# A change to a kernel

A Trainium2 kernel in Tile for eight cores. Each change is traced through the code before it is run; then its result is given, and at the end why.

## The inputs

From the reference program:

~~~python
kernel_name = 'mk_seq_preln_d1_jaxref_r8_267e6a'
~~~

The reference program's inputs, by name, type and shape, before any split over the cores:

~~~text
L0_attn_x: bfloat16 [32, 256, 128]
L0_attn_Wz: bfloat16 [128, 128]
L0_attn_bz: bfloat16 [128]
L0_attn_Wh: bfloat16 [128, 128]
L0_attn_bh: bfloat16 [128]
L0_ffn_ln_g: bfloat16 [128]
L0_ffn_ln_b: bfloat16 [128]
L0_ffn_abel_w: bfloat16 [128, 128]
L0_ffn_abel_b: bfloat16 [128]
L0_ffn_gate_w_moe: bfloat16 [128, 8]
L0_ffn_gate_b_moe: bfloat16 [8]
L0_ffn_w1: bfloat16 [8, 128, 512]
L0_ffn_b1: bfloat16 [8, 512]
L0_ffn_w2: bfloat16 [8, 512, 128]
L0_ffn_b2: bfloat16 [8, 128]
L0_ffn_gens: bfloat16 [3, 128, 128]
L0_ffn_mix_w: bfloat16 [256, 1]
L0_ffn_mix_b: bfloat16 [1]
~~~

## The kernel

This version passes the check below. Parts that the changes do not touch are left out, as marked.

~~~python
import concourse.bass as bass
import concourse.tile as tile
from concourse import mybir
from concourse.replica_groups import get_cc_xor_peer_info
F32 = mybir.dt.float32
BF16 = mybir.dt.bfloat16
U32 = mybir.dt.uint32
I32 = mybir.dt.int32
ET = mybir.EngineType
ENG = [ET.PE, ET.Activation, ET.DVE, ET.Pool, ET.SP]
AF = mybir.ActivationFunctionType
OP = mybir.AluOpType
EPS = 1e-5
NB = 4
TICK, TICK0 = 3.4133, 1.587
LEAD = 0.3
LIM = 4.0
NT = 3
C = 64
def input_shard_spec():
    return {"L0_attn_x": (("core_a", "core_b", "hbm"), None, None)}
PRIO = {}
LAT = {("PE", "PE"): 0.0, ("PE", "ACT"): 0.197, ("PE", "DVE"): 0.196, ("DVE", "DVE"): 0.127, ("DVE", "ACT"): 0.128, ("DVE", "PE"): 0.165,
       ("DVE", "Pool"): 0.155, ("Pool", "DVE"): 0.07, ("Pool", "Pool"): 0.095, ("Pool", "ACT"): 0.08, ("Pool", "PE"): 0.12,
       ("ACT", "DVE"): 0.152, ("ACT", "PE"): 0.17, ("ACT", "Pool"): 0.15, ("ACT", "ACT"): 0.1}
class Plan:
    def __init__(self, slots, ready, free):
        self.ops, self.writer, self.slots = [], {}, slots
        self.ready, self.free = ready, free
    def op(self, eng, dur, fn, r=(), w=(), pr=0, alloc=None, rel=None, lat=0.0, alt=(), seq=()):
        deps = []
        for k in r:
            deps.append(self.writer[k] if k in self.writer else float(self.ready[k]))
        seq = [self.writer[k] for k in seq]
        alloc, rel = [(v,) if isinstance(v, str) else tuple(v or ()) for v in (alloc, rel)]
        if w:
            pr = PRIO.get(w[0], pr)
        o = dict(eng=eng, dur=dur, name=w[0] if w else "", fn=fn, opts=[(eng, dur, fn), *alt], deps=deps, seq=seq, pr=(pr, len(self.ops)), alloc=alloc, rel=rel, lat=lat)
        self.ops.append(o)
        for k in w:
            self.writer[k] = o
        return o
    def order(self):
        free = dict(self.free)
        slots = {k: [0.0] * n for k, n in self.slots.items()}
        left, users, ready, done = {}, {}, [], []
        ops = [o for o in self.ops if o["pr"][0] < 60]
        for o in ops:
            ds = [d for d in o["deps"] + o["seq"] if isinstance(d, dict)]
            left[id(o)] = len(ds)
            o["t0"] = max([0.0] + [d for d in o["deps"] if isinstance(d, float)])
            o["at"] = [o["t0"]] * len(o["opts"])
            for d in ds:
                users.setdefault(id(d), []).append(o)
            if not ds:
                ready.append(o)
        rate, cols = [1.2, 1.2], [0.0, 2000.0]
        while ready:
            best, cand = None, []
            for o in ready:
                if not all(slots[k] for k in o["alloc"]):
                    continue
                ts = max((min(slots[k]) for k in o["alloc"]), default=0.0)
                end = None
                for k, (eng, dur, fn) in enumerate(o["opts"]):
                    t = max(ts, free[eng], o["at"][k])
                    if end is None or t + dur < end - 1e-9:
                        end, st, pick = t + dur, t, k
                cand.append((st, pick, o))
                if best is None or st < best:
                    best, be = st, o["opts"][pick][0]
            assert best is not None, "no operation can start"
            t, pick, o = min((c for c in cand if c[0] <= best + 0.03 and c[2]["opts"][c[1]][0] == be), key=lambda c: c[2]["pr"])
            o["eng"], dur, o["fn"] = o["opts"][pick]
            if be == "PE":
                k = int((t - TICK0) // TICK)
                while len(rate) <= k + 1:
                    m = len(rate) - 1
                    rate.append(1.2 if cols[m] < 3150 else 2.4 if rate[m] == 1.2 else 1.95)
                    cols.append(0.0)
                cols[k + 1] += 1950 * dur
                dur *= 1.95 / rate[k + 1]
            o["start"], o["end"] = t, t + dur
# ... lines 84 to 89 left out
            done.append(o)
            for u in users.get(id(o), ()):
                left[id(u)] -= 1
                for k, (eng, _, _) in enumerate(u["opts"]):
                    u["at"][k] = max(u["at"][k], o["end"] + o["lat"] + (LAT.get((be, eng), 0.15) if o in u["deps"] else 0.0))
                if not left[id(u)]:
                    ready.append(u)
        assert len(done) == len(ops), "an operation waits for itself"
        return sorted(done, key=lambda o: o["start"])
def kernel(tc, ins, outs):
    nc = tc.nc
# ... lines 101 to 103 left out
    with (
        tc.sbuf_pool(name="const", bufs=1) as cp,
        tc.sbuf_pool(name="work", bufs=2) as wp,
        tc.tile_pool(name="scratch", bufs=1, space=bass.MemoryType.DRAM) as dp,
# ... lines 108 to 111 left out
    ):
        nc.scalar.preload_act_table_set("gelu_and_others")
        xt = [cp.tile([128, 2, 128], BF16, name=f"x{b}") for b in range(NB)]
        xv = [x_in[b].rearrange("(p j) d -> p j d", j=2) for b in range(NB)]
        wzr = cp.tile([128, 128], BF16, name="wzr")
        whr = cp.tile([128, 128], BF16, name="whr")
        gens = cp.tile([128, 3, 128], BF16, name="gens")
        awg = cp.tile([128, 136], BF16, name="awg")
        bzr = cp.tile([1, 128], BF16, name="bzr")
        bias = cp.tile([128, 136], BF16, name="bias")
        rows = cp.tile([5, 128], BF16, name="rows")
        b1r = cp.tile([8, 512], BF16, name="b1r")
        hmb = cp.tile([128, 1], BF16, name="hmb")
        b2z = cp.tile([128, 2, 128], BF16, name="b2z")
        w1a, w2a = cp.tile([128, 8, 512], BF16, name="w1a"), cp.tile([128, 8, 512], BF16, name="w2a")
        w1 = [w1a[:, 4 * q:4 * q + 4, :] for q in range(2)]
        w2 = [w2a[:, 4 * q:4 * q + 4, :].rearrange("p e (c d) -> p e c d", c=4) for q in range(2)]
        ones_f = cp.tile([128, 128], F32, name="ones_f")
        ident = cp.tile([128, 128], BF16, name="ident")
        mhalf = cp.tile([128, 4], F32, name="mhalf")
        ones = cp.tile([128, 128], BF16, name="ones")
        half = cp.tile([128, 256], BF16, name="half")
        kw = [cp.tile([128, 128], BF16, name=f"kw{h}") for h in range(2)]
        umat = cp.tile([128, 128], BF16, name="umat")
        iota8 = cp.tile([128, 8], F32, name="iota8")
        iotac = cp.tile([128, C], BF16, name="iotac")
        sidx = cp.tile([128, 1], F32, name="sidx")
# ... lines 139 to 144 left out
        nc.vector.memset(half[:], 0.5)
        nc.gpsimd.affine_select(out=ident[:], in_=ones_f[:], pattern=[[-1, 128]], base=0,
                                channel_multiplier=1, compare_op=OP.is_equal, fill=0.0)
        cI = cp.tile([128, NT, 128], BF16, name="cI")
        mTx = [cp.tile([128, 2, 2, 128], BF16, name=f"mTx{h}") for h in range(2)]
# ... lines 150 to 168 left out
        warm = psh.tile([128, 512], F32, tag="h", name="warm")
# ... lines 170 to 183 left out
        K = Plan(dict(t0=1, z0=1, t1=1, z1=1, h=2, y=2, hh=4), ready, eng0)
        D = {}
        V, S, G, T = nc.vector, nc.scalar, nc.gpsimd, nc.tensor
        def pe(cols, n=1):
            return (max(cols, 50) / 1.95 + 6 * n) / 1000.0
        wT = cp.tile([128, 2, 128], BF16, name="wT")
        cols = cp.tile([128, 8], F32, name="cols")
        b1c = cp.tile([128, 4, 8], F32, name="b1c")
        hmf = cp.tile([128, 1], F32, name="hmf")
        m2c = cp.tile([128, 1], BF16, name="m2c")
        NI = cp.tile([128, 129], BF16, name="NI")
        def f():
            D["wps"] = psf.tile([128, 2, 128], BF16, tag="z1", name="wps")
            T.transpose(D["wps"][:, 0, :], wzr[:], ident[:])
            T.transpose(D["wps"][:, 1, :], whr[:], ident[:])
# ... lines 199 to 201 left out
        def f():
            D["bzp"] = psf.tile([128, 1], F32, tag="t1", name="bzp")
            T.matmul(D["bzp"][:], bzr[:], half[0:1, 0:1], start=True, stop=True)
        K.op("PE", 0.15, f, r=["bz"], w=["bzp"], pr=0.5, alloc="t1")
        K.op("DVE", 0.07, lambda: V.tensor_copy(out=cols[:, 5:6], in_=D["bzp"][:]), r=["bzp"], w=["hbz"], pr=0.5, rel="t1")
        def f():
            D["cps"] = psf.tile([128, 8], BF16, tag="z0", name="cps")
            T.transpose(D["cps"][:, 0:5], rows[:], ident[0:5, 0:5])
# ... lines 210 to 216 left out
        def f():
            G.affine_select(out=umat[:], in_=ones_f[:], pattern=[[1, 128]], base=0, channel_multiplier=-1, compare_op=OP.is_ge, fill=0.0)
            G.iota(iota8[:], [[1, 8]], base=0, channel_multiplier=0, allow_small_or_imprecise_dtypes=True)
            G.iota(iotac[:], [[1, C]], base=1, channel_multiplier=0, allow_small_or_imprecise_dtypes=True)
            G.iota(sidx[:], [[0, 1]], base=1, channel_multiplier=1, allow_small_or_imprecise_dtypes=True)
# ... lines 222 to 224 left out
        def f():
            D["b1p"] = psf.tile([128, 4, 8], BF16, tag="z1", name="b1p")
            b1v = b1r[:].rearrange("e (p c) -> e c p", c=4)
            for c in range(4):
                T.transpose(D["b1p"][:, c, :], b1v[:, c, :], ident[0:8, 0:8])
        K.op("PE", 0.2, f, r=["b1r", "ident"], w=["b1p"], pr=6, alloc="z1")
        K.op("DVE", 0.1, lambda: V.tensor_copy(out=b1c[:], in_=D["b1p"][:]), r=["b1p"], w=["b1c"], pr=5, rel="z1")
        xnT = cp.tile([128, 1024], BF16, name="xnT")
        m8 = [cp.tile([128, 4, 8], F32, name=f"m8_{h}") for h in range(2)]
        ix = [cp.tile([128, 4, 8], U32, name=f"ix_{h}") for h in range(2)]
        xh, abT, base = {}, {}, {}
        def front(b, pr, early):
# ... lines 237 to 239 left out
            mk = lambda k, s, d: cp.tile(s, d, name=f"{k}{b}")
# ... lines 241 to 265 left out
            def f():
                D[n("tp")] = psf.tile([128, 2, 128], BF16, tag=t_, name="tp")
                for j in range(2):
                    T.transpose(D[n("tp")][:, j, :], xn[:, j, :], ident[:])
            op("PE", pe(256, 2), f, r=[n("xn0"), n("xn1"), "ident"], w=[n("tp")], pr=pr, alloc=t_)
            op("ACT", 0.264, lambda: S.activation(x1T[:].rearrange("d p j -> d j p"), D[n("tp")][:], AF.Copy), r=[n("tp")], w=[n("x1T")], pr=pr, rel=t_,
               alt=[("DVE", 0.331, lambda: V.tensor_copy(out=x1T[:].rearrange("d p j -> d j p"), in_=D[n("tp")][:]))])
            rhs = x1T[:].rearrange("d p j -> d (p j)")
            def f():
                D[n("zh")] = psf.tile([128, 2, 256], F32, tag=z_, name="zh")
                T.matmul(D[n("zh")][:, 0, :], wT[:, 0, :], rhs, start=True, stop=True)
            op("PE", pe(256), f, r=[n("x1T"), "wT"], w=[n("zh0")], pr=pr, alloc=z_)
            def f():
                T.matmul(D[n("zh")][:, 1, :], wT[:, 1, :], rhs, start=True, stop=False)
                T.matmul(D[n("zh")][:, 1, :], bias[:, 0:128], half[:], start=False, stop=True)
            op("PE", pe(512, 2), f, r=[n("zh0"), "bh"], w=[n("zh1")], pr=pr)
            op("ACT", 0.358, lambda: S.activation(th[:], D[n("zh")][:, 0, :], AF.Tanh, bias=cols[:, 5:6], scale=0.5),
               r=[n("zh0"), "hbz", n("zh1")], w=[n("th")], pr=pr)
            op("Pool", 0.363, lambda: G.tensor_scalar(out=aa[:], in0=th[:], scalar1=-0.5, scalar2=0.5 + 1e-8, op0=OP.mult, op1=OP.add),
               r=[n("th")], w=[n("aa")], pr=pr)
            op("DVE", 0.335, lambda: V.scalar_tensor_tensor(out=bb[:], in0=th[:], scalar=1.0, in1=D[n("zh")][:, 1, :], op0=OP.add, op1=OP.mult),
               r=[n("th"), n("zh1")], w=[n("bb")], pr=pr, rel=z_)
            op("DVE", 0.582, lambda: V.tensor_tensor_scan(out=hs[:], data0=aa[:], data1=bb[:], initial=0.0, op0=OP.mult, op1=OP.add),
               r=[n("aa"), n("bb")], w=[n("hs")], pr=pr)
            hv = hs[:].rearrange("e (p j) -> e j p", j=2)
            def f():
                D[n("hp")] = psf.tile([128, 2, 128], F32, tag=t_, name="hp")
                for j in range(2):
                    T.matmul(D[n("hp")][:, j, :], ident[:], x[:, j, :], start=True, stop=False)
                    T.matmul(D[n("hp")][:, j, :], hv[:, j, :], ident[:], start=False, stop=True)
            op("PE", pe(512, 4), f, r=[n("hs"), "ident"], w=[n("hp")], pr=pr, alloc=t_)
            for j in range(2):
                op("DVE", 0.202, lambda j=j: V.bn_stats(out=st2[:, j, :], in_=D[n("hp")][:, j, :]), r=[n("hp")], w=[n(f"st2{j}")], pr=pr)
            for j in range(2):
                op("DVE", 0.075, lambda j=j: V.bn_aggr(out=mv2[:, j, :], in_=st2[:, j, :]), r=[n(f"st2{j}")], w=[n(f"mv2{j}")], pr=pr)
            op("DVE", 0.07, lambda: V.tensor_scalar(out=v2[:, 0:2], in0=mv2[:, :, 1], scalar1=1.0 + EPS, scalar2=EPS * EPS, op0=OP.mult, op1=OP.add),
               r=[n("mv20"), n("mv21")], w=[n("v2")], pr=pr)
            op("Pool", 0.664, lambda: G.tensor_tensor(out=r2[:, 0:2], in0=v2[:, 0:2], in1=mhalf[:, 0:2], op=OP.pow), r=[n("v2")], w=[n("r2")], pr=pr)
            op("DVE", 0.07, lambda: V.tensor_scalar(out=v2[:, 2:4], in0=mv2[:, :, 1], scalar1=EPS, scalar2=None, op0=OP.add),
               r=[n("r2")], w=[n("v2b")], pr=pr + 4)
            op("Pool", 0.664, lambda: G.tensor_tensor(out=r2[:, 2:4], in0=v2[:, 2:4], in1=mhalf[:, 0:2], op=OP.pow), r=[n("v2b")], w=[n("r2b")], pr=pr + 4.5)
            nm2 = mk("nm2_", [128, 2], F32)
            if early:
                op("DVE", 0.07, lambda: V.scalar_tensor_tensor(out=nm2[:], in0=mv2[:, :, 0], scalar=-1.0, in1=r2[:, 0:2], op0=OP.mult, op1=OP.mult), r=[n("r2")], w=[n("nm2")], pr=pr)
                op("ACT", 0.36, lambda: S.activation(xh[b][:, 1, :], D[n("hp")][:, 1, :], AF.Identity, scale=r2[:, 1:2], bias=nm2[:, 1:2]),
                   r=[n("nm2"), n("mv20"), n("mv21")], w=[n("xh1")], pr=pr)
            for j in range(1 if early else 2):
                op("DVE", 0.256, lambda j=j: V.tensor_scalar(out=xh[b][:, j, :], in0=D[n("hp")][:, j, :], scalar1=mv2[:, j, 0:1], scalar2=r2[:, j:j + 1],
                                                             op0=OP.subtract, op1=OP.mult), r=[n("r2")], w=[n(f"xh{j}")], pr=pr,
                   rel=t_ if j else None, seq=[n("xh0")] if j else ())
            if early:
                op("PE", 0.001, lambda: None, r=[n("xh0"), n("xh1")], w=[n("xhx")], pr=pr, rel=t_)
            def f():
                D[n("tp2")] = psf.tile([128, 256], BF16, tag=t_, name="tp2")
                for j in range(2):
                    T.transpose(D[n("tp2")][:, j * 128:(j + 1) * 128], xh[b][:, j, :], ident[:])
            op("PE", pe(256, 2), f, r=[n("xh0"), n("xh1")], w=[n("tp2")], pr=pr, alloc=t_)
            nT = xnT[:, b * 256:(b + 1) * 256]
            op("ACT", 0.45, lambda: S.activation(nT, D[n("tp2")][:], AF.Identity, scale=cols[:, 0:1], bias=cols[:, 1:2]),
               r=[n("tp2"), "cols"], w=[n("xnT")], pr=pr, rel=t_,
               alt=[("DVE", 0.319, lambda: V.tensor_scalar(out=nT, in0=D[n("tp2")][:], scalar1=cols[:, 0:1], scalar2=cols[:, 1:2], op0=OP.mult, op1=OP.add))])
            def f():
                D[n("ag")] = psf.tile([128, 2, 8], F32, tag=t_, name="ag")
                for j in range(2):
                    T.matmul(D[n("ag")][:, j, :], xnT[:, b * 256 + j * 128: b * 256 + (j + 1) * 128], awg[:, 128:136], start=True, stop=False)
                    T.matmul(D[n("ag")][:, j, :], ones[:], bias[:, 128:136], start=False, stop=True)
            op("PE", 0.14, f, r=[n("xnT"), "awg", "bias"], w=[n("ag")], pr=pr, alloc=t_)
            def f():
                D[n("at")] = psf.tile([128, 256], F32, tag=z_, name="at")
                T.matmul(D[n("at")][:], awg[:, 0:128], nT, start=True, stop=True)
            op("PE", pe(256), f, r=[n("xnT"), "awg"], w=[n("at")], pr=pr + 0.2, alloc=z_)
            h, q = b // 2, 2 * (b % 2)
            def f():
                for j in range(2):
                    V.max(out=m8[h][:, q + j, :], in_=D[n("ag")][:, j, :])
                for j in range(2):
                    V.max_index(out=ix[h][:, q + j, :], in_max=m8[h][:, q + j, :], in_values=D[n("ag")][:, j, :])
            op("DVE", 0.3, f, r=[n("ag")], w=[n("ix")], pr=pr, rel=t_)
            op("ACT", 0.358, lambda: S.activation(abT[b][:].rearrange("p j d -> p (j d)"), D[n("at")][:], AF.Gelu, bias=cols[:, 4:5]),
               r=[n("at")], w=[n("abT")], pr=pr + 0.3, rel=z_)
            def f():
                G.tensor_scalar(out=r1p[:], in0=r2[:, 2:4], scalar1=1.0, scalar2=1.0, op0=OP.mult, op1=OP.add)
                G.tensor_tensor(out=mr[:], in0=v2[:, 0:2], in1=r2[:, 0:2], op=OP.mult)
                G.tensor_tensor(out=mr[:], in0=mr[:], in1=r1p[:], op=OP.mult)
            op("Pool", 0.55, f, r=[n("r2b")], w=[n("mr")], pr=pr + 5)
            for j in range(2):
                op("Pool", 0.421, lambda j=j: G.tensor_scalar(out=bs[:, j, :], in0=xh[b][:, j, :], scalar1=mr[:, j:j + 1], scalar2=mv2[:, j, 0:1],
                                                              op0=OP.mult, op1=OP.add), r=[n("mr"), n(f"xh{j}")], w=[n(f"bs{j}")], pr=pr + 5)
            def f():
                D[n("bp")] = psy.tile([128, 2, 128], F32, tag="y", name="bp")
                for j in range(2):
                    T.matmul(D[n("bp")][:, j, :], abT[b][:, j, :], ident[:], start=True, stop=True)
            op("PE", pe(256, 2), f, r=[n("abT"), n("bs0"), n("bs1")], w=[n("bp")], pr=pr + 6, alloc="y")
            op("DVE", 0.335, lambda: V.tensor_tensor(out=base[b][:], in0=D[n("bp")][:], in1=bs[:], op=OP.add), r=[n("bp"), n("bs0"), n("bs1")], w=[n("base")],
               pr=pr + 5.5, rel="y")
        kd = [dp.tile([128, 128], BF16, name=f"kd{h}") for h in range(2)]
        kb = [cp.tile([128, 2, 1024], BF16, name=f"kb{h}") for h in range(2)]
        keyv = [kw[h][:].rearrange("p (j b q) -> p b j q", j=2, b=2) for h in range(2)]
        kT = [cp.tile([128, 128], BF16, name=f"kT{h}") for h in range(2)]
        fl = cp.tile([1, 8], F32, name="fl")
        fi = cp.tile([1, 1], I32, name="fi")
        def route(h, pr):
            n = lambda k: f"{k}.h{h}"
            mkt = lambda k, s, d: cp.tile(s, d, name=f"{k}h{h}")
            ixf, oh, mk = mkt("ixf", [128, 4, 2], F32), mkt("oh", [128, 4, 2, 8], F32), mkt("mk", [128, 4, 8], BF16)
            dl, tw, ww, ow = mkt("dl", [128, 4], F32), mkt("tw", [128, 4], F32), mkt("ww", [128, 4, 2], F32), mkt("ow", [128, 4, 2, 8], F32)
            op = K.op
            ixs = [f"ix.{2 * h}", f"ix.{2 * h + 1}"]
            op("DVE", 0.075, lambda: V.tensor_copy(out=ixf[:], in_=ix[h][:, :, 0:2]), r=ixs, w=[n("ixf")], pr=pr)
            op("DVE", 0.075, lambda: V.tensor_tensor(out=dl[:], in0=m8[h][:, :, 0], in1=m8[h][:, :, 1], op=OP.subtract), r=ixs, w=[n("dl")], pr=pr)
            op("ACT", 0.097, lambda: S.activation(tw[:], dl[:], AF.Tanh, scale=0.5), r=[n("dl")], w=[n("tw")], pr=pr)
            op("DVE", 0.135, lambda: V.tensor_tensor(out=oh[:], in0=iota8[:].unsqueeze(1).unsqueeze(1).to_broadcast([128, 4, 2, 8]),
                                                     in1=ixf[:].unsqueeze(3).to_broadcast([128, 4, 2, 8]), op=OP.is_equal), r=[n("ixf"), "iota"], w=[n("oh")], pr=pr)
            op("DVE", 0.102, lambda: V.tensor_tensor(out=mk[:], in0=oh[:, :, 0, :], in1=oh[:, :, 1, :], op=OP.add), r=[n("oh")], w=[n("mk")], pr=pr)
            def f():
                D[n("cum")] = psf.tile([128, 2, 4, 8], F32, tag="t0", name="cum")
                T.matmul(D[n("cum")][:, 0].rearrange("p a e -> p (a e)"), umat[:], mk[:].rearrange("p a e -> p (a e)"), start=True, stop=True)
                T.matmul(D[n("cum")][0:1, 1].rearrange("p a e -> p (a e)"), ones[:, 0:1], mk[:].rearrange("p a e -> p (a e)"), start=True, stop=True)
            op("PE", 0.05, f, r=[n("mk"), "iota"], w=[n("cum")], pr=pr, alloc="t0")
            def f():
                V.tensor_scalar(out=ww[:, :, 0], in0=tw[:], scalar1=0.5, scalar2=0.5, op0=OP.mult, op1=OP.add)
                V.tensor_scalar(out=ww[:, :, 1], in0=tw[:], scalar1=-0.5, scalar2=0.5, op0=OP.mult, op1=OP.add)
            op("DVE", 0.142, f, r=[n("tw")], w=[n("ww")], pr=pr + 1.5)
            op("DVE", 0.102, lambda: V.tensor_tensor(out=keyv[h][:, :, :, 0:8], in0=D[n("cum")][:, 0].rearrange("p (b j) e -> p b j e", b=2),
                                                     in1=mk[:].rearrange("p (b j) e -> p b j e", b=2), op=OP.mult), r=[n("cum")], w=[n("key")], pr=pr)
            op("DVE", 0.1, lambda: V.tensor_reduce(out=fl[0:1, h:h + 1], in_=D[n("cum")][0:1, 1].rearrange("p a e -> p (a e)"), axis=mybir.AxisListType.X, op=OP.max),
               r=[n("cum")], w=[n("fl")], pr=pr + 0.1, rel="t0", seq=[n("key")])
            op("DVE", 0.135, lambda: V.tensor_tensor(out=ow[:], in0=oh[:], in1=ww[:].unsqueeze(3).to_broadcast([128, 4, 2, 8]), op=OP.mult),
               r=[n("ww")], w=[n("ow")], pr=pr + 1.5)
            owv = ow[:].rearrange("p (b j) k e -> p b j k e", b=2)
            op("DVE", 0.102, lambda: V.tensor_tensor(out=keyv[h][:, :, :, 8:16], in0=owv[:, :, :, 0, :], in1=owv[:, :, :, 1, :], op=OP.add),
               r=[n("ow"), n("key")], w=[n("wk")], pr=pr + 1.5)
            def f():
                D[n("kp")] = psf.tile([128, 128], BF16, tag="t1", name="kp")
                T.transpose(D[n("kp")][:], kw[h][:], ident[:])
            op("PE", pe(128), f, r=[n("wk")], w=[n("kp")], pr=pr + 1.5, alloc="t1")
            op("ACT", 0.158, lambda: S.activation(kT[h][:], D[n("kp")][:], AF.Copy), r=[n("kp")], w=[n("kT")], pr=pr + 1.5, rel="t1",
               alt=[("DVE", 0.198, lambda: V.tensor_copy(out=kT[h][:], in_=D[n("kp")][:]))])
            op("SP", 0.6, lambda: nc.sync.dma_start(out=kd[h][:, :], in_=kT[h][:]), r=[n("kT")], w=[n("kd")], pr=pr, lat=2.0)
            def f():
                for j in range(2):
                    src = kd[h][64 * j:64 * j + 64, :].rearrange("(b q) t -> b q t", b=2)[:, 0:8, :].rearrange("b q t -> b (q t)")
                    nc.sync.dma_start(out=kb[h][64 * j:64 * j + 64], in_=src.unsqueeze(0).to_broadcast([64, 2, 1024]))
            op("SP", 1.2, f, r=[n("kd")], w=[n("kb")], pr=pr, lat=3.0)
        mT = [cp.tile([128, 2, 2, 128], BF16, name=f"mT{h}") for h in range(2)]
        xga = cp.tile([128, 8, 2, 4, C], BF16, name="xga")
        wsl = cp.tile([128, 8, 4], F32, name="wsl")
        ysb = cp.tile([128, 8, 4, 128], BF16, name="ysb")
        def gather(h, pr, pool):
            n = lambda k: f"{k}.h{h}"
            D[n("P")] = cp.tile([128, 4, 8, C], BF16, name=f"P{h}")
            P = D[n("P")]
            xg = xga[:, :, h]
            for a in range(4):
                b, j = 2 * h + a // 2, a % 2
                gt = f"z{a % 2}" if h else "h"
                i0 = iotac[:].unsqueeze(1).to_broadcast([128, 8, C])
                i1 = keyv[h][:, a // 2, j, 0:8].unsqueeze(2).to_broadcast([128, 8, C])
                if a in pool:
                    K.op("Pool", 1.0, lambda a=a, i0=i0, i1=i1: G.tensor_tensor(out=P[:, a], in0=i0, in1=i1, op=OP.subtract), r=[n("key")], w=[n(f"Pd{a}")], pr=pr)
                    K.op("DVE", 0.2, lambda a=a: V.tensor_scalar(out=P[:, a].rearrange("p e s -> p (e s)"), in0=P[:, a].rearrange("p e s -> p (e s)"), scalar1=0.0,
                                                                 scalar2=None, op0=OP.is_equal), r=[n(f"Pd{a}")], w=[n(f"P{a}")], pr=pr)
                else:
                    K.op("DVE", 0.602, lambda a=a, i0=i0, i1=i1: V.tensor_tensor(out=P[:, a], in0=i0, in1=i1, op=OP.is_equal), r=[n("key")], w=[n(f"P{a}")], pr=pr)
                def f(a=a, b=b, j=j, gt=gt):
                    D[n(f"gp{a}")] = (psf if h else psh).tile([128, 8, C], F32, tag=gt, name="gp")
                    T.matmul(D[n(f"gp{a}")][:].rearrange("p e s -> p (e s)"), xh[b][:, j, :], P[:, a].rearrange("p e s -> p (e s)"), start=True, stop=True)
                K.op("PE", pe(512), f, r=[n(f"P{a}"), f"xh{j}.{b}"], w=[n(f"gp{a}")], pr=pr, alloc=gt)
                K.op("ACT", 0.664, lambda a=a: S.activation(xg[:, :, a, :], D[n(f"gp{a}")][:], AF.Identity, scale=cols[:, 0:1], bias=cols[:, 1:2]),
                     r=[n(f"gp{a}"), "cols"], w=[n(f"xg{a}")], pr=pr, rel=gt,
                     alt=[("DVE", 0.719, lambda a=a: V.tensor_scalar(out=xg[:, :, a, :], in0=D[n(f"gp{a}")][:], scalar1=cols[:, 0:1], scalar2=cols[:, 1:2],
                                                                     op0=OP.mult, op1=OP.add))])
            def f():
                D[n("wsp")] = psy.tile([128, 8, 2], F32, tag="y", name="wsp")
                for a in range(4):
                    b, j = a // 2, a % 2
                    for e in range(8):
                        T.matmul(D[n("wsp")][64 * j:64 * j + 64, e, b:b + 1], P[:, a, e, :], keyv[h][:, b, j, 8 + e:9 + e], start=True, stop=True)
            K.op("PE", 0.75, f, r=[n(f"P{a}") for a in range(4)] + [n("wk")], w=[n("wsp")], pr=8 + h, alloc="y")
            K.op("DVE", 0.081, lambda: V.tensor_copy(out=wsl[:, :, 2 * h:2 * h + 2], in_=D[n("wsp")][:]), r=[n("wsp")], w=[n("wsl")], pr=pr + 0.6, rel="y")
        def expert(e, hs, pr, split=False):
            n = lambda k: f"{k}.{e}.{hs[0]}"
            nh = len(hs)
            xgs = [f"xg{a}.h{h}" for a in range(4) for h in hs]
            w1v = w1[e // 4][:, e % 4, :].rearrange("d (p c) -> d c p", c=4)
            rhs = xga[:, e, hs[0]:hs[0] + nh].rearrange("p h a s -> p (h a s)")
            w = 256 * nh
            per = 2 // nh
            pairs = [2 * h + b for h in hs for b in range(2)]
            p0 = pairs[0]
            for c0 in range(0, 4, per):
                def f(c0=c0):
                    if c0 == 0:
                        D[n("hh")] = wp.tile([128, 4, 512], BF16, tag="hh", bufs=4, name="hh")
                    hp = D[n(f"hp{c0}")] = psh.tile([128, 512], F32, tag="h", name="hps")
                    for c in range(per):
                        T.matmul(hp[:, c * w:(c + 1) * w], w1v[:, c0 + c, :], rhs, start=True, stop=True)
                K.op("PE", pe(512, per), f, r=xgs + [f"w1_{e // 4}"], w=[n(f"hp{c0}")], pr=pr, alloc=("h",) if c0 else ("h", "hh"), seq=[n(f"hp{c0 - per}")] if c0 else ())
                for c in range(per):
                    K.op("ACT", 0.358 if nh == 1 else 0.571,
                         lambda c=c, c0=c0: S.activation(D[n("hh")][:, c0 + c, 0:w], D[n(f"hp{c0}")][:, c * w:(c + 1) * w], AF.Gelu, bias=b1c[:, c0 + c, e:e + 1]),
                         r=[n(f"hp{c0}"), "b1c"], w=[n(f"hh{c0 + c}")], pr=pr, rel="h" if c == per - 1 else None, seq=[n(f"hh{c0 + c - 1}")] if c0 + c else ())
            for i, p in enumerate(pairs):
                def f(i=i, p=p):
                    if i == 0:
                        D[n("yp")] = psy.tile([128, 4, 128], F32, tag="y", name="yp")
                    for c in range(4):
                        T.matmul(D[n("yp")][:, i, :], D[n("hh")][:, c, i * 128:(i + 1) * 128], w2[e // 4][:, e % 4, c, :], start=(c == 0), stop=(c == 3))
                K.op("PE", pe(512, 4), f, r=[n(f"hh{c}") for c in range(4)] + [f"w2_{e // 4}"] + ([n(f"yp{i - 1}")] if i else []),
                     w=[n(f"yp{i}")], pr=pr + 0.015, alloc="y" if i == 0 else None, rel="hh" if i == len(pairs) - 1 else None)
            for q0, m in [(i, 1) for i in range(len(pairs))] if split else [(0, len(pairs))]:
                q1 = p0 + q0
                K.op("DVE", 0.07 + 0.133 * m, lambda q0=q0, q1=q1, m=m: V.tensor_tensor(out=ysb[:, e, q1:q1 + m, :], in0=D[n("yp")][:, q0:q0 + m, :],
                                                                                        in1=wsl[:, e, q1:q1 + m].unsqueeze(2).to_broadcast([128, m, 128]), op=OP.mult),
                     r=[n(f"yp{q0 + m - 1}")] + [f"wsl.h{h}" for h in hs], w=[f"ysb{e}.{q}" for q in range(q1, q1 + m)], pr=pr,
                     rel="y" if q0 + m == len(pairs) else None, seq=[f"ysb{e}.{q1 - 1}"] if q0 else ())
        pt = [cp.tile([128, 2, 8, 128], BF16, name=f"pt{h}") for h in range(2)]
        def scatter(h, order, pr):
            n = lambda k: f"{k}.h{h}"
            K.op("DVE", 0.663, lambda: V.tensor_scalar(out=pt[h][:].rearrange("p b e t -> p (b e t)"), in0=kb[h][:].rearrange("p b f -> p (b f)"), scalar1=sidx[:], scalar2=None,
                                                       op0=OP.is_equal), r=[n("kb"), "sidx"], w=[n("pt")], pr=pr)
            tags = [["t0", "t1"], ["z0", "z1"]] if h else [["t0", "t1"]]
            sp = D[n("sp")] = {}
            def bank(j, b):
                return sp[j, b * h][:, b * (1 - h), :]
            def start(q):
                def f():
                    for j in range(2):
                        sp[j, q] = psf.tile([128, 4, 128], F32, tag=tags[q][j], name="sp")
                    bs_ = slice(q, q + 1) if h else slice(0, 2)
                    for j in range(2):
                        T.matmul(sp[j, q][:, 0:2 - h, :], ident[:], mTx[h][:, bs_, j, :], start=True, stop=False)
                    for b in [q] if h else range(2):
                        for j in range(2):
                            r = slice(64 * j, 64 * j + 64)
                            T.matmul(bank(j, b), b2z[r, b, :], kT[h][r, :], start=False, stop=False)
                return f
            for q in range(h + 1):
                K.op("PE", 0.4 if h else 0.55, start(q), r=["kT.h0", "kT.h1", "b2z", "ovf"] + [f"xg{a}.h1" for a in range(4)] + ["ix.3", "abT.3"],
                     w=[n(f"b{q}")], pr=pr + 0.02, alloc=tags[q])
            prev = [n(f"b{q}") for q in range(h + 1)]
            for i, (es, bs_) in enumerate(order):
                def f(es=es, bs_=bs_):
                    for e in es:
                        for b in bs_:
                            for j in range(2):
                                r = slice(64 * j, 64 * j + 64)
                                T.matmul(bank(j, b), ysb[r, e, 2 * h + b, :], pt[h][r, b, e, :], start=False, stop=(e == order[-1][0][-1] and (h == 1 or b == 1)))
                K.op("PE", 0.2 + 0.07 * len(es) * len(bs_), f, r=[f"ysb{e}.{2 * h + b}" for e in es for b in bs_] + prev + [n("pt")], w=[n(f"s{i}")], pr=pr - 0.1)
                prev = [n(f"s{i}")]
            for q in range(h + 1):
# ... lines 517 to 522 left out
        SG = cp.tile([128, 3, 128], BF16, name="SG")
        AT = cp.tile([128, 2, 128], BF16, name="AT")
        L2 = cp.tile([128, 3, 128], BF16, name="L2")
        sq = cp.tile([128, 3, 128], BF16, name="sq")
        Hs = [cp.tile([128, 3, 128], BF16, name=f"H{i}") for i in range(2)]
        PT = cp.tile([128, 128], BF16, name="PT")
        R = cp.tile([128, 129], BF16, name="R")
        RT = cp.tile([128, 128], BF16, name="RT")
        def rotation(pr):
# ... lines 532 to 535 left out
            def f():
                D["gT"] = psy.tile([128, 3, 128], BF16, tag="y", name="gT")
                for g in range(3):
                    T.transpose(D["gT"][:, g, :], gens[:, g, :], ident[:])
# ... lines 540 to 543 left out
            def f():
                D["e2"] = psy.tile([128, 3, 128], F32, tag="y", name="e2")
                for g in range(3):
                    T.matmul(D["e2"][:, g, :], SG[:, g, :], gens[:, 0, :] if g == 0 else AT[:, g - 1, :], start=True, stop=True)
# ... lines 548 to 550 left out
            def f():
                D["fn"] = psy.tile([1, 3, 128], F32, tag="y", name="fn")
                T.matmul(D["fn"][:].rearrange("p g d -> p (g d)"), ones[:, 0:1], sq[:].rearrange("p g d -> p (g d)"), start=True, stop=True)
# ... lines 554 to 556 left out
            for i in range(NT, -1, -1):
                def f(i=i):
                    D[f"eps{i}"] = psy.tile([128, 3, 128], F32, tag="y", name="eps")
                    T.matmul(D[f"eps{i}"][:], ident[:], SG[:], start=True, stop=False)
                    T.matmul(D[f"eps{i}"][:], cI[:, i - 1, :] if i else ident[:], ident[:].unsqueeze(1).to_broadcast([128, 3, 128]), start=False, stop=i == NT)
                op("PE", pe(768, 2), f, r=["SGa", "SGb", "cI"] + (["L2"] if i == NT else [f"H{i + 2}"] if i < NT - 1 else []), w=[f"ea{i}"], pr=pr, alloc="y")
                if i < NT:
                    def f(i=i, cur=cur):
                        for g in range(3):
                            T.matmul(D[f"eps{i}"][:, g, :], L2[:, g, :], Hs[cur][:, g, :], start=False, stop=g == 2)
# ... lines 567 to 571 left out
            X = D["X"] = Hs[cur]
            def f():
                D["pt_"] = psy.tile([128, 128], F32, tag="y", name="pt_")
                T.matmul(D["pt_"][:], X[:, 1, :], X[:, 0, :], start=True, stop=True)
            op("PE", pe(128), f, r=["H"], w=["pt_"], pr=pr, alloc="y")
            op(**evac(128, lambda: PT[:], lambda: D["pt_"][:]), r=["pt_"], w=["PT"], pr=pr, rel="y")
            def f():
                D["rp"] = psy.tile([128, 2, 128], F32, tag="y", name="rp")
                T.matmul(D["rp"][:, 0, :], PT[:], X[:, 2, :], start=True, stop=True)
                T.matmul(D["rp"][:, 1, :], X[:, 2, :], PT[:], start=True, stop=True)
# ... lines 582 to 584 left out
            def f():
                D["rm"] = psy.tile([128, 1], F32, tag="y", name="rm")
                T.matmul(D["rm"][:], RT[:], m2c[:], start=True, stop=True)
            op("PE", 0.05, f, r=["RT", "m2c"], w=["rm"], pr=pr, alloc="y")
            op(**evac(1, lambda: R[:, 128:129], lambda: D["rm"][:]), r=["rm", "Ra"], w=["R"], pr=pr, rel="y")
        hb, hx = cp.tile([128, 4, 128], F32, name="hb"), cp.tile([128, 4, 128], BF16, name="hx")
        xs, yw = cp.tile([128, 1, 128], BF16, name="xs"), cp.tile([128, 128], BF16, name="yw")
        wov, wvs, wq = cp.tile([128, 8, 8], F32, name="wov"), cp.tile([128, 8, 1], F32, name="wvs"), cp.tile([128, 1, 1], F32, name="wq")
        mTf = cp.tile([128, 8, 128], F32, name="mTf")
        w1s, w2s = cp.tile([128, 1, 512], BF16, name="w1s"), cp.tile([128, 1, 512], BF16, name="w2s")
        b1s, kk = cp.tile([128, 4, 1], F32, name="b1s"), cp.tile([128, 2], F32, name="kk")
        idf = cp.tile([128, 2, 128], F32, name="idf")
        XS = cp.tile([128, 3, 2, 128], F32, name="XS")
        xa, xe = cp.tile([128, 2, 128], F32, name="xa"), cp.tile([128, 2, 128], F32, name="xe")
        def peek():
            D["v"] = nc.values_load(fi[0:1, 0:1], engines=ENG, min_val=0, max_val=1)
        def beyond():
            X = D["X"]
            with tc.If(D["v"] > 0):
# ... lines 604 to 607 left out
                with tc.For_i(0, 8, 1) as e:
# ... lines 609 to 614 left out
                    with tc.For_i(0, 8, 1) as q:
                        V.tensor_copy(out=xs[:], in_=xnT[:].rearrange("d (q t) -> d q t", q=8)[:, bass.ds(q, 1), :])
                        V.tensor_copy(out=wq[:], in_=wvs[:, bass.ds(q, 1), :])
                        hp = psf.tile([128, 4, 128], F32, tag="z0", name="hpx")
# ... lines 619 to 622 left out
                        yp = psf.tile([128, 128], F32, tag="z1", name="ypx")
# ... lines 624 to 626 left out
                        tr = psf.tile([128, 128], BF16, tag="z0", name="trx")
# ... lines 628 to 636 left out
                def step(src, add, scale):
                    eps = [psf.tile([128, 128], F32, tag=f"z{q}", name=f"epx{q}") for q in range(2)]
                    for q in range(2):
                        T.matmul(eps[q][:], src[:, 1 - q, :], xe[:, q, :], start=True, stop=False)
                        T.matmul(eps[q][:], add, src[:, q, :], start=False, stop=True)
                    for q in range(2):
                        V.tensor_scalar(out=xe[:, q, :], in0=eps[q][:], scalar1=scale, scalar2=None, op0=OP.mult)
# ... lines 644 to 654 left out
                pp = psf.tile([128, 128], F32, tag="z0", name="ppx")
                T.matmul(pp[:], X[:, 1, :], X[:, 0, :], start=True, stop=True)
                V.tensor_copy(out=PT[:], in_=pp[:])
                rp = psf.tile([128, 2, 128], F32, tag="z1", name="rpx")
# ... lines 659 to 662 left out
                rm = psf.tile([128, 1], F32, tag="z0", name="rmx")
# ... lines 664 to 666 left out
            def f():
                V.tensor_tensor(out=fl[0:1, 5:6], in0=fl[0:1, 0:1], in1=fl[0:1, 1:2], op=OP.max)
                V.tensor_scalar(out=fl[0:1, 5:6], in0=fl[0:1, 5:6], scalar1=float(C), scalar2=None, op0=OP.is_gt)
            K.op("DVE", 0.35, f, r=["fl.h0", "fl.h1"], w=["flc"], pr=pr - 0.5)
            def f():
                V.tensor_reduce(out=fl[0:1, 6:7], in_=fl[0:1, 2:5], axis=mybir.AxisListType.X, op=OP.max)
                V.tensor_scalar(out=fl[0:1, 6:7], in0=fl[0:1, 6:7], scalar1=LIM, scalar2=None, op0=OP.is_gt)
                V.tensor_tensor(out=fi[:], in0=fl[0:1, 5:6], in1=fl[0:1, 6:7], op=OP.max)
# ... lines 675 to 682 left out
        every = [cp.tile([128, 8, 2, 128], BF16, name=f"every{b}") for b in range(NB)]
        mine = [every[b][:, 0] for b in range(NB)]
        def tail(b, pr):
            n = lambda k: f"{k}.{b}"
            h, z_ = b // 2, f"z{b % 2}"
            t, g = cp.tile([128, 2], F32, name=f"t{b}"), cp.tile([128, 2], F32, name=f"g{b}")
            ps, tag = (psh, "h") if h else (psy, "y")
            def f():
                nz = D[n("nz")] = ps.tile([128, 2, 129], F32, tag=tag, name="nz")
                T.matmul(nz[:, 0, :], abT[b][:, 0, :], NI[:], start=True, stop=False)
                T.matmul(nz[:, 1, :], abT[b][:, 1, :], NI[:], start=False, stop=False)
            K.op("PE", pe(258, 2), f, r=["NI", "NIc", n("abT")] + ([f"hh3.{e}.1" for e in (both + tuple(alone))[-1:]] if h else ["s1.h0"]), w=[n("na")], pr=pr - 0.1, alloc=tag)
            def f():
                for j in range(2):
                    T.matmul(D[n("nz")][:, j, :], mT[h][:, j, b % 2, :], R[:], start=False, stop=j == 1)
# ... lines 698 to 749 left out
        def filler():
            T.matmul(psh.tile([128, 256], F32, tag="h", name="warm2")[:], half[:, 0:128], half[:], start=True, stop=True)
        def filler0():
            T.matmul(psh.tile([128, 128], F32, tag="h", name="warm1")[:], half[:, 0:128], half[:, 0:128], start=True, stop=True)
# ... lines 754 to 760 left out
        at = min(i for i, o in enumerate(ops) if o["name"].startswith("nz."))
# ... lines 762 to 769 left out
~~~

## The check

Each version is built for the chip and then run in the instruction-level simulator with its race detector on. The run must end, and the outputs must be finite and agree with the reference within bounds. A version can fail by a data race, a semaphore race, a deadlock, NaN or inf, wrong values, a read of memory that it has not written, or a refusal by the build. The simulator fills memory that was never written with NaN and refuses most reads of bytes that still belong to an earlier tile. Tile gives a tile its slot at its first write; tiles of one tag take their slots in the order in which the code first writes them, while other ready work may be reordered; a deadlock over slots is found when the kernel is built.

## Change 1, to the kernel above

~~~diff
--- before.py
+++ after.py
@@ -19,7 +19,69 @@
 C = 64
 def input_shard_spec():
     return {"L0_attn_x": (("core_a", "core_b", "hbm"), None, None)}
-PRIO = {}
+PRIO = {
+    "wps": 8.12, "wTa": 22.91, "wT": -21.06, "bzp": 12.73, "hbz": -60.26, "cps": 12.88, "cols": -10.39, "m2c": 3.93, "NIc": -56.06, "hmf": 18.04,
+    "NI": 32.91, "iota": 14.14, "sidx": -88.65, "b1p": 2.79, "b1c": -48.8, "st0.0": 33.12, "st1.0": 17.13, "mv0.0": 2.12, "mv1.0": -7.41,
+    "ve.0": 11.92, "rs.0": -70.44, "nm.0": -12.25, "xn0.0": -11.24, "xn1.0": -46.07, "tp.0": 41.72, "x1T.0": -3.67, "zh0.0": 6.85, "zh1.0": 26.21,
+    "th.0": -54.72, "aa.0": -60.21, "bb.0": -20.77, "hs.0": -154.15, "hp.0": -9.89, "st20.0": -64.73, "st21.0": 13, "mv20.0": 31.83,
+    "mv21.0": -20.96, "v2.0": 25.34, "r2.0": 43.44, "v2b.0": -107.82, "r2b.0": 9.66, "nm2.0": -48.66, "xh1.0": -3.53, "xh0.0": -30.51,
+    "xhx.0": -59.01, "tp2.0": 14.5, "xnT.0": 44.26, "ag.0": -15.92, "at.0": -15.53, "ix.0": 30.3, "abT.0": -88.39, "mr.0": -41.81, "bs0.0": -26.55,
+    "bs1.0": -92.1, "bp.0": 9.22, "base.0": -0.82, "st0.1": 15.7, "st1.1": 13.04, "mv0.1": -23.17, "mv1.1": -46.65, "ve.1": 26.7, "rs.1": -1.69,
+    "nm.1": -20.41, "xn0.1": 38.76, "xn1.1": 39.73, "tp.1": 38.92, "x1T.1": 29.12, "zh0.1": 8.67, "zh1.1": 40.15, "th.1": 28.94, "aa.1": 36.99,
+    "bb.1": 34.73, "hs.1": -14.14, "hp.1": -15.51, "st20.1": 9.05, "st21.1": -14.6, "mv20.1": 0.65, "mv21.1": 5.03, "v2.1": -73.13, "r2.1": 22.71,
+    "v2b.1": 12.91, "r2b.1": -4.53, "nm2.1": -96.4, "xh1.1": -26.31, "xh0.1": -4.15, "xhx.1": -32.27, "tp2.1": 22.27, "xnT.1": -7.55, "ag.1": -42.52,
+    "at.1": 33.47, "ix.1": -21.35, "abT.1": -65.88, "mr.1": 6.56, "bs0.1": -80.16, "bs1.1": 41.51, "bp.1": -56.74, "base.1": -102.65,
+    "ixf.h0": -9.63, "dl.h0": 9.16, "tw.h0": -32.12, "oh.h0": 41.18, "mk.h0": -25.79, "cum.h0": 9.51, "ww.h0": -19.47, "key.h0": 18.63,
+    "fl.h0": -11.14, "ow.h0": -17.27, "wk.h0": 30.82, "kp.h0": -8.09, "kT.h0": 42.27, "kd.h0": 31.86, "kb.h0": 29.78, "gT": 45, "SGb": 18.09,
+    "SGa": 37.15, "AT": 28.36, "e2": 34.86, "L2": 9.52, "sq": 1.79, "fn": 30.45, "fln": 40.07, "ea3": -41.14, "H3": -31.48, "ea2": -12.84,
+    "eb2": -6.73, "H2": 18.89, "ea1": -91.91, "eb1": -33.89, "H1": 45, "ea0": 28.89, "eb0": -1.07, "H0": 45, "pt_": 42.92, "PT": 35.31, "rp": 44.91,
+    "Ra": 18.16, "RT": 7.56, "rm": 13.34, "R": 22.42, "st0.2": 14.41, "st1.2": 45, "mv0.2": -4.33, "mv1.2": 33.15, "ve.2": -6.37, "rs.2": 37.79,
+    "xn0.2": -107.5, "xn1.2": -40.14, "tp.2": -19.62, "x1T.2": 18.5, "zh0.2": -3.64, "zh1.2": 7.09, "th.2": 11.14, "aa.2": 43.06, "bb.2": 32.91,
+    "hs.2": 20.15, "hp.2": -8.09, "st20.2": 0.22, "st21.2": -80.76, "mv20.2": 10.37, "mv21.2": 0.28, "v2.2": -16.67, "r2.2": 9.39, "v2b.2": 37.01,
+    "r2b.2": 6.49, "xh0.2": 2.26, "xh1.2": 26.65, "tp2.2": 31.23, "xnT.2": -0.39, "ag.2": 19.8, "at.2": 38.54, "ix.2": 9.04, "abT.2": 44.12,
+    "mr.2": -58.33, "bs0.2": 0.68, "bs1.2": 18.42, "bp.2": 42.91, "base.2": -13.55, "st0.3": 8.89, "st1.3": 32.75, "mv0.3": 32.14, "mv1.3": -70.64,
+    "ve.3": -19.81, "rs.3": -15.37, "xn0.3": -20.24, "xn1.3": -52.45, "tp.3": 9.16, "x1T.3": 31.58, "zh0.3": 11.27, "zh1.3": 45, "th.3": -34.14,
+    "aa.3": -9.8, "bb.3": -89.91, "hs.3": 17.66, "hp.3": 39.77, "st20.3": 32.53, "st21.3": 45, "mv20.3": -88.09, "mv21.3": 8.01, "v2.3": -15.15,
+    "r2.3": -11.24, "v2b.3": 7.95, "r2b.3": -24.27, "xh0.3": -1.5, "xh1.3": -99.67, "tp2.3": -47.8, "xnT.3": -41.99, "ag.3": -3.34, "at.3": -20.12,
+    "ix.3": 26.12, "abT.3": -15.15, "mr.3": 6.4, "bs0.3": -5.03, "bs1.3": 13.06, "bp.3": 17.62, "base.3": 28.62, "P0.h0": -10.56, "gp0.h0": 12.08,
+    "xg0.h0": -4.39, "P1.h0": 2.5, "gp1.h0": 21.74, "xg1.h0": -3.19, "P2.h0": -48.84, "gp2.h0": -53.06, "xg2.h0": 15.87, "Pd3.h0": -18.85,
+    "P3.h0": -0.05, "gp3.h0": -118.55, "xg3.h0": -28.18, "wsp.h0": 13.7, "wsl.h0": 12.15, "ixf.h1": -59.8, "dl.h1": 17.8, "tw.h1": 18.56,
+    "oh.h1": -63.96, "mk.h1": 34.25, "cum.h1": -53.72, "ww.h1": -19.93, "key.h1": -37.77, "fl.h1": -23.11, "ow.h1": -1.59, "wk.h1": -30.43,
+    "kp.h1": 4.19, "kT.h1": -139.61, "kd.h1": -43.22, "kb.h1": 26.34, "Pd0.h1": -5.05, "P0.h1": -27.44, "gp0.h1": -26.37, "xg0.h1": 7.99,
+    "Pd1.h1": -75.75, "P1.h1": 19.28, "gp1.h1": 25.02, "xg1.h1": 19.07, "Pd2.h1": -102.68, "P2.h1": 17.98, "gp2.h1": 31.62, "xg2.h1": -70.76,
+    "Pd3.h1": -20.52, "P3.h1": 23.94, "gp3.h1": 36.09, "xg3.h1": -34.17, "wsp.h1": 10.45, "wsl.h1": -47.76, "hp0.0.0": -23.6, "hh0.0.0": 17.53,
+    "hh1.0.0": -49.2, "hp2.0.0": 0.65, "hh2.0.0": -45.2, "hh3.0.0": 3.45, "yp0.0.0": 17.19, "yp1.0.0": -54.99, "ysb0.0": -42.29, "hp0.1.0": -123.99,
+    "hh0.1.0": 4.2, "hh1.1.0": -72.67, "hp2.1.0": -54.96, "hh2.1.0": -66.24, "hh3.1.0": -15.15, "yp0.1.0": -23.49, "yp1.1.0": 45, "ysb1.0": -39.65,
+    "hp0.2.0": -174.31, "hh0.2.0": 4.37, "hh1.2.0": -59.84, "hp2.2.0": -29.17, "hh2.2.0": -38.93, "hh3.2.0": 35.15, "yp0.2.0": 4.64, "yp1.2.0": 6.73,
+    "ysb2.0": -19.81, "hp0.3.0": -20.97, "hh0.3.0": -31.74, "hh1.3.0": -39.15, "hp2.3.0": 23.47, "hh2.3.0": 38.53, "hh3.3.0": -34.11,
+    "yp0.3.0": -4.67, "yp1.3.0": 3.4, "ysb3.0": 30.61, "hp0.4.0": -37.7, "hh0.4.0": -52.45, "hh1.4.0": 2.99, "hp2.4.0": -69.18, "hh2.4.0": 13.11,
+    "hh3.4.0": 4.47, "yp0.4.0": -25.9, "yp1.4.0": 43.06, "ysb4.0": 8.94, "hp0.5.0": -27.34, "hh0.5.0": -43.49, "hp1.5.0": -5.02, "hh1.5.0": -1.08,
+    "hp2.5.0": -44.11, "hh2.5.0": -10.31, "hp3.5.0": -63.95, "hh3.5.0": 34.04, "yp0.5.0": 6.7, "yp1.5.0": 45, "yp2.5.0": 15.82, "yp3.5.0": 2.25,
+    "ysb5.0": 28.45, "hp0.6.0": 0.42, "hh0.6.0": -27.36, "hp1.6.0": -41.44, "hh1.6.0": 19.05, "hp2.6.0": -24.94, "hh2.6.0": 41.33, "hp3.6.0": -39.62,
+    "hh3.6.0": 25.83, "yp0.6.0": 44.53, "yp1.6.0": -18.86, "yp2.6.0": -63.81, "yp3.6.0": 8.68, "ysb6.0": -23.41, "hp0.7.0": -43.44,
+    "hh0.7.0": -81.66, "hp1.7.0": -1.04, "hh1.7.0": -58.82, "hp2.7.0": -78.88, "hh2.7.0": 26.98, "hp3.7.0": -8.35, "hh3.7.0": -107.26,
+    "yp0.7.0": -18.97, "yp1.7.0": -98.98, "yp2.7.0": 3.05, "yp3.7.0": -14.29, "ysb7.0": 25.1, "hp0.0.1": 35.56, "hh0.0.1": 30.5, "hh1.0.1": -2.56,
+    "hp2.0.1": -45.94, "hh2.0.1": 3.22, "hh3.0.1": 44.75, "yp0.0.1": 1.48, "yp1.0.1": -24.53, "ysb0.2": -80.38, "hp0.1.1": 3.38, "hh0.1.1": -11.36,
+    "hh1.1.1": 43.75, "hp2.1.1": 29.82, "hh2.1.1": 24.47, "hh3.1.1": 3.21, "yp0.1.1": -7.26, "yp1.1.1": 5.31, "ysb1.2": 41.39, "hp0.2.1": 34.7,
+    "hh0.2.1": -43.87, "hh1.2.1": -23.3, "hp2.2.1": -19.88, "hh2.2.1": -7.26, "hh3.2.1": -27.09, "yp0.2.1": 35.05, "yp1.2.1": 16.8, "ysb2.2": -26.38,
+    "hp0.3.1": 0.74, "hh0.3.1": -5.44, "hh1.3.1": -83.11, "hp2.3.1": -96.25, "hh2.3.1": -77.88, "hh3.3.1": -23.13, "yp0.3.1": -17.9,
+    "yp1.3.1": -71.91, "ysb3.2": 29.63, "hp0.4.1": 43.66, "hh0.4.1": 43.43, "hh1.4.1": -0.38, "hp2.4.1": -46.43, "hh2.4.1": 5.62, "hh3.4.1": -49.45,
+    "yp0.4.1": 25.09, "yp1.4.1": 40.76, "ysb4.2": 11.45, "ysb4.3": -5.49, "flc": -1.24, "fi": 38.03, "pkPE": 37.29, "pkDVE": 43.83, "pk": -13.74,
+    "ovPE": 37.49, "ovDVE": -30.46, "ovf": 4.95, "pt.h0": 44.79, "b0.h0": 28.59, "s0.h0": -22.69, "s1.h0": 1.65, "mT0.0": -161.9, "mT1.0": 32.12,
+    "na.0": 3.94, "nz.0": -73.15, "t.0": -61.23, "g.0": 23.09, "mine0.0": -27.26, "mine1.0": -16.83, "na.1": -54.86, "nz.1": -43.87, "t.1": -72.9,
+    "g.1": -19.7, "mine0.1": -12.65, "mine1.1": -13.66, "pt.h1": -66.81, "b0.h1": 41.56, "b1.h1": -77.48, "s0.h1": -69.44, "s1.h1": -47.38,
+    "s2.h1": -36.08, "mT0.2": 4.11, "mT1.2": -55.15, "mT0.3": -86.15, "mT1.3": 6.46, "na.2": 44.31, "nz.2": -22.88, "t.2": 33.95, "g.2": 17.75,
+    "mine0.2": -14.76, "mine1.2": -15.11, "na.3": 43.98, "nz.3": -30.39, "t.3": -25.13, "g.3": 12.34, "mine0.3": -28.94, "mine1.3": -25.12,
+    "send0": 32.25, "fil0": 99, "fil1": 99, "fil2": 99, "fil3": 50, "fil4": 99, "fil5": 99, "fil6": 99, "fil7": 99, "fil8": 50, "fil9": 99,
+    "fil10": 99, "fil11": 99, "fil12": 99, "fil13": 99, "fil14": 50, "fil15": 99, "fil16": 50, "fil17": 99, "fil18": 99, "fil19": 99, "fil20": 50,
+    "fil21": 99, "fil22": 99, "fil23": 99, "fil24": 50, "fil25": 50, "fil26": 50, "fil27": 99, "fil28": 99, "fil29": 99, "fil30": 99, "fil31": 99,
+    "fil32": 50, "fil33": 99, "fil34": 99, "fil35": 99, "fil36": 50, "fil37": 99, "fil38": 50, "fil39": 50, "fil40": 50, "fil41": 50, "fil42": 50,
+    "fil43": 50, "fil44": 99, "fil45": 50, "fil46": 99, "fil47": 99, "fil48": 99, "fil49": 99, "fil50": 99, "fil51": 99, "fil52": 99, "fil53": 99,
+    "fil54": 99, "fil55": 50, "fil56": 99, "fil57": 99, "fil58": 99, "fil59": 99, "fil60": 99, "fil61": 99, "fil62": 99, "fil63": 99, "fil64": 99,
+    "fil65": 99, "fil66": 99, "fil67": 99, "fil68": 99, "fil69": 99,
+}
+HOLD = {
+}
 LAT = {("PE", "PE"): 0.0, ("PE", "ACT"): 0.197, ("PE", "DVE"): 0.196, ("DVE", "DVE"): 0.127, ("DVE", "ACT"): 0.128, ("DVE", "PE"): 0.165,
        ("DVE", "Pool"): 0.155, ("Pool", "DVE"): 0.07, ("Pool", "Pool"): 0.095, ("Pool", "ACT"): 0.08, ("Pool", "PE"): 0.12,
        ("ACT", "DVE"): 0.152, ("ACT", "PE"): 0.17, ("ACT", "Pool"): 0.15, ("ACT", "ACT"): 0.1}
@@ -48,7 +110,7 @@
         for o in ops:
             ds = [d for d in o["deps"] + o["seq"] if isinstance(d, dict)]
             left[id(o)] = len(ds)
-            o["t0"] = max([0.0] + [d for d in o["deps"] if isinstance(d, float)])
+            o["t0"] = max([HOLD.get(o["name"], 0.0)] + [d for d in o["deps"] if isinstance(d, float)])
             o["at"] = [o["t0"]] * len(o["opts"])
             for d in ds:
                 users.setdefault(id(d), []).append(o)
@@ -391,7 +453,7 @@
             op("DVE", 0.1, lambda: V.tensor_reduce(out=fl[0:1, h:h + 1], in_=D[n("cum")][0:1, 1].rearrange("p a e -> p (a e)"), axis=mybir.AxisListType.X, op=OP.max),
                r=[n("cum")], w=[n("fl")], pr=pr + 0.1, rel="t0", seq=[n("key")])
             op("DVE", 0.135, lambda: V.tensor_tensor(out=ow[:], in0=oh[:], in1=ww[:].unsqueeze(3).to_broadcast([128, 4, 2, 8]), op=OP.mult),
-               r=[n("ww")], w=[n("ow")], pr=pr + 1.5)
+               r=[n("ww"), n("oh")], w=[n("ow")], pr=pr + 1.5)
             owv = ow[:].rearrange("p (b j) k e -> p b j k e", b=2)
             op("DVE", 0.102, lambda: V.tensor_tensor(out=keyv[h][:, :, :, 8:16], in0=owv[:, :, :, 0, :], in1=owv[:, :, :, 1, :], op=OP.add),
                r=[n("ow"), n("key")], w=[n("wk")], pr=pr + 1.5)
~~~

### Trace

1. The hunks in order.
 - Hunk 1 fills `PRIO` with one number per operation name and adds an empty `HOLD`. It touches no buffer directly. It alters the `pr` in `pr = PRIO.get(w[0], pr)`, and through it the emission order, and so the slot turns of tags t0, t1, z0, z1, h, y and hh.
 - Hunk 2 takes `HOLD.get(o["name"], 0.0)` in place of 0.0 in `t0`.
 - Hunk 3 adds `n("oh")` to the reads of `ow`, which uses tiles oh, ww and ow.

2. Hunk 2. `HOLD` is a module-level empty dict, so every lookup gives 0.0. `o["name"]` exists, since `op` sets `name=w[0] if w else ""`. The value of `t0` is unchanged, and this closes.

3. Can a priority break a recorded dependency? An operation enters `ready` only when `left[id(u)]` is 0. Its earliest start `u["at"][k]` is at least `o["end"]` plus latencies that are never negative in the printed table. The return sorts by `start`. So a reader named in `r` or `seq` is emitted after its writer for any priority. Only an unrecorded dependency can be broken.

4. Hunk 3 is such a case. `ow` multiplies `oh` by `ww`. `ww` follows `tw`, `dl` and `ixs`, while `oh` follows `ixf`. For h0 the priorities are oh 41.18 and ow -17.27, so `ow` could have been emitted before `oh` was written. With `r=[n("ww"), n("oh")]` it cannot be. `oh` is registered as a writer a few lines earlier, so the `K.writer` lookup finds it.

5. Do other reads in `route` lack an edge?
 - `mk` follows `oh`, and `cum` follows `mk` and `iota`.
 - `key` reads cum and mk, and follows `cum`.
 - `wk` names `ow` and `key`, and `kp` follows `wk`, so both written parts of kw exist.
 - `fl` has `seq=[n("key")]`, so t0 is released after both readers of cum.
 - `kT`, `kd` and `kb` are a chain.
 No gap is found here.

6. Does `front` lack an edge? First block, b=0:
 - tp, x1T, zh0 and zh1 chain. th names zh0, hbz and zh1. bb and hs name both their inputs.
 - `v2` names mv20 and mv21. `v2b` comes after r2 and writes columns 2:4, while `r2` reads 0:2.
 - `nm2` reads mv2 and r2, and r2 implies v2 and both mv2.
 - xh0 and xh1 follow r2, and tp2 names both.
 - `abT` uses cols[:, 4:5] without naming "cols", but at follows xnT, which names "cols".
 - `mr` reads v2[:, 0:2] and r2, both before r2b.
 - `bs` names mr and xh.
 Blocks 2 and 3 take the non-early path, where xh1 has `seq=[n("xh0")]` before releasing t_. No gap.

7. `gather` and `expert`.
 - `P` compares iotac with key. "iota" comes transitively through cum, and the function that fills iota8 fills iotac too.
 - `gp` names P and xh. `xg` names gp and cols.
 - `wsp` names all four P and `wk`, which it needs for columns 8:16.
 - D[n("hh")] is created when c0 is 0, and later hp steps have `seq` on the previous one.
 - With `per` 2 the hp steps are 0 and 2; with `per` 1 they are 0, 1, 2 and 3. The table has those names.
 - yp0 names hh0 to hh3, yp1 names yp0, and ysb names the last yp and wsl of its halves.
 No gap.

8. Is PSUM slot order kept? A candidate needs `all(slots[k] for k in o["alloc"])` and starts no earlier than the slot's free time, so a new tile's first write is emitted after the old tile's releasing operation. For t0 in block 0: tp, rel x1T; hp, rel xhx, which names xh0 and xh1; tp2, rel xnT; ag, rel ix. Each releasing operation covers the printed readers. Tile's release of the old tile therefore has every accessor ahead of it in the code.

9. Can the new order deadlock over slots in the planner, ending in "no operation can start"?
 - Tag y has two slots. A yp of half 0 holds y until ysb, which needs wsl.h0, and `wsp.h0` needs y. Two yp ahead of wsp would lock. But yp follows gp, xg, hp and four gelus, while wsp follows only the P's and wk. Priority chooses only among starts within 0.03 on one engine. wsp.h0 at 13.7 is then likely first, though no edge proves it.
 - Tag h also has two slots. `na.2` and `na.3` take h and wait for mT, and of the expert operations only hh3 of the last expert in `both + tuple(alone)` gates them. An hp for another expert later than that would lock. Their priorities 44.31 and 43.98 put them late, which favours experts that are already ready.
 These stay possible and are not settled by the printed lines, since the complete plan cannot be formed by hand.

10. Rotation shares y too: `ea2` needs SGa, SGb and cI, and may take y before L2 exists. The other slot still serves e2 and fn unless a waiting yp holds it. ea1 follows H3 and ea0 follows H2. For the tail of half 0, na follows s1.h0, which follows `ovf`; whether ovf names R is left out.

11. PSUM accumulation. In zh, zh1's `start=True` comes after zh0's single matmul is complete, so cleared bits harm nothing; the Trainium skill says bits are cleared, not data. In nz, j=0 starts and j=1 has `start=False` in the same bank, within one function, so priority cannot split them. In yp the parts chain by yp{i-1}. The scatter's s chain uses `prev`, so the accumulation order holds.

12. Fillers. Names with 99 fall to `o["pr"][0] < 60` and are dropped; those with 50 stay. Each printed filler writes only its own h tile, which no printed operation reads. Every other table value is at most 45, so no working operation is dropped. Nothing shows a missing writer.

13. Engine ordering. All printed accesses are on tiles, and Tile derives semaphores from the code order, so in this kernel, where the scatter's two row tiles write PSUM tiles of their own, a permutation keeping each read after its write brings no race. The deps of ovf, pk, fi and send are left out.

14. Forecast. The riskiest new access is `ow` reading oh, closed by `r=[n("ww"), n("oh")]`. All other printed reads have a direct or transitive edge. The remaining danger is a planner slot lock over y or h, possible but not shown, and an unprinted edge. A pass is the more likely result.

Verdict before the run: it passes the check (chance of passing: 74 in 100).

### Result

The version passed the check.

## Why change 1 passed

A near version read memory that it had not written, or went out of bounds:

~~~text
concourse.bass_interp.WorkerFailure: Worker process crashed during simulation: 1 (exit code 1), 2 (exit code 1), 3 (exit code 1), 4 (exit code 1), 5 (exit code 1), 6 (exit code 1), 7 (exit code 1), 8 (exit code 1)
Worker 1 raised RuntimeError: Attempt to read data for sbuf tensor ohh0_297 (id: 134) accessed memory that's uninitialized
(The other workers' errors are in this exception's `raised`, and on stderr.)
~~~

From that version to this one:

~~~diff
--- before.py
+++ after.py
@@ -454,5 +454,5 @@
                r=[n("cum")], w=[n("fl")], pr=pr + 0.1, rel="t0", seq=[n("key")])
             op("DVE", 0.135, lambda: V.tensor_tensor(out=ow[:], in0=oh[:], in1=ww[:].unsqueeze(3).to_broadcast([128, 4, 2, 8]), op=OP.mult),
-               r=[n("ww")], w=[n("ow")], pr=pr + 1.5)
+               r=[n("ww"), n("oh")], w=[n("ow")], pr=pr + 1.5)
             owv = ow[:].rearrange("p (b j) k e -> p b j k e", b=2)
             op("DVE", 0.102, lambda: V.tensor_tensor(out=keyv[h][:, :, :, 8:16], in0=owv[:, :, :, 0, :], in1=owv[:, :, :, 1, :], op=OP.add),
~~~

The place most open to breakage is `ow`, which multiplies `oh` by `ww`. Its old reads were `r=[n("ww")]`, and `ww` follows `tw`, `dl` and the `ix` operations, never `oh`. `oh` hangs on `ixf` and `iota`. So `order()` was free to emit `ow` before `oh`; with the new table, `oh.h0` at 41.18 against `ow.h0` at -17.27 pushes that way.

The rule comes from the code: `left[id(o)]` counts only operations named in `r` and `seq`, and the result is sorted by start. A read named there neither directly nor through a chain of other operations has no place in the order. `r=[n("ww"), n("oh")]` holds `ow` until `oh` has ended.

The near version lacks only `n("oh")`, and its message names `ohh0_297` as uninitialized; that is the tile `oh` of half 0. The message does not name the reading instruction. The differing line makes `ow` the reader, since `mk` already names `oh`.

Before the change `PRIO` was empty, so `ow` had `pr + 1.5` against `pr` for `oh`. That preference, with the longer path through `tw`, likely kept the order; no edge did.

On a chip. No chip run of this version is shown, and a pass in the simulator leaves that open.

The trace in hindsight. The forecast was right, and step 4 decided it: it found the missing edge and the line that supplies it. Step 9 says "`wsp.h0` needs y" and that "Two yp ahead of wsp would lock"; the pass shows no planner or slot lock in this build, though step 9 only judged that likely, from the longer path to `yp` and from priorities. Step 8's printed releases hold: `xhx` names `xh0` and `xh1`. Steps 9, 10 and 13 rested partly on left-out lines (`both`, `alone`, `ovf`, `send`), and the pass settles their doubts for this table only.

To carry over. When a change replaces priorities in a list scheduler that orders only by declared reads, compare every tile that each operation reads with its `r` and `seq` entries, following them transitively.
